# A change to a kernel

A Trainium2 kernel in Tile for eight cores. Each change is traced through the code before it is run; then its result is given, and at the end why.

## The inputs

From the reference program:

~~~python
kernel_name = 'mk_conv_attn_hybrid_d2_conv_nchw512_r2_e1adaa'
~~~

The reference program's inputs, by name, type and shape, before any split over the cores:

~~~text
x: bfloat16 [4, 256, 32, 32]
L0_conv_wk: bfloat16 [128, 256]
L0_conv_bk: bfloat16 [128]
L0_conv_wv: bfloat16 [128, 256]
L0_conv_bv: bfloat16 [128]
L0_conv_wq: bfloat16 [128, 256]
L0_conv_bq: bfloat16 [128]
L0_conv_wwg: bfloat16 [128, 128]
L0_conv_bn1_g: bfloat16 [128]
L0_conv_bn1_b: bfloat16 [128]
L0_conv_bn1_m: bfloat16 [128]
L0_conv_bn1_v: bfloat16 [128]
L0_conv_wout: bfloat16 [256, 128]
L0_conv_bout: bfloat16 [256]
L0_conv_bn2_g: bfloat16 [256]
L0_conv_bn2_b: bfloat16 [256]
L0_conv_bn2_m: bfloat16 [256]
L0_conv_bn2_v: bfloat16 [256]
L1_attn_w_qkv: bfloat16 [256, 768]
L1_attn_w_out: bfloat16 [256, 256]
L1_attn_b_out: bfloat16 [256]
L1_ffn_Wr: bfloat16 [256, 8]
L1_ffn_W1: bfloat16 [8, 256, 1024]
L1_ffn_b1: bfloat16 [8, 1024]
L1_ffn_W2: bfloat16 [8, 1024, 256]
L1_ffn_b2: bfloat16 [8, 256]
~~~

## The kernel

This version passes the check below.

~~~python
import numpy as np
import ml_dtypes
import concourse.bass as bass
from concourse import mybir
from concourse.kernels.custom_comms.operand import get_peer_info
from concourse.libnrt import PhysicalAddress, logical_to_physical_core_id
BF = mybir.dt.bfloat16
F32 = mybir.dt.float32
F32R = mybir.dt.float32r
I32 = mybir.dt.int32
I16 = mybir.dt.int16
U32 = mybir.dt.uint32
AF = mybir.ActivationFunctionType
ALU = mybir.AluOpType
AX = mybir.AxisListType
ET = mybir.EngineType
def input_shard_spec():
    return {"x": (("core_a", "core_b"), None, None, None)}
def kernel(tc, ins, outs):
    nc = tc.nc
    out = outs[0]
    mm = nc.tensor.matmul
    V_, A_, G_ = nc.vector, nc.scalar, nc.gpsimd
    cst = np.zeros((128, 532), dtype=np.float32)
    cst[:, 0:128] = np.eye(128)
    cst[:, 128:256] = np.triu(np.ones((128, 128)), 1)
    cst[:, 256:384] = np.eye(128) - 1.0 / 256.0
    cst[:, 384:512] = -1.0 / 256.0
    cst[:, 512:520] = 1.0 / 256.0
    cst[:, 520:528] = np.arange(8)[None, :]
    cst[:, 528:532] = np.kron(np.eye(4), np.ones((32, 1)))
    cst_d = nc.inline_tensor(cst.astype(ml_dtypes.bfloat16), name="cst_table")
    with (
        tc.sbuf_pool(name="cp", bufs=1) as cp,
        tc.sbuf_pool(name="wp", bufs=1) as wp,
        tc.psum_pool(name="pp", bufs=1) as psum,
        tc.manual_schedule(engines={ET.PE, ET.DVE, ET.Activation, ET.Pool}),
    ):
        names = iter(range(10 ** 6))
        def bank(b, shape=(128, 512), dtype=F32):
            return psum.tile(list(shape), dtype, name=f"b{b}_{next(names)}", offset=2048 * b)
        xf = ins["x"][0].rearrange("(g p) h w -> p g (h w)", p=128)
        xb = cp.tile([128, 2, 1024], BF, name="xb")
        cstt = cp.tile([128, 532], BF, name="cstt")
        wkvq = cp.tile([128, 3, 256], BF, name="wkvq")
        pra = cp.tile([2, 128], BF, name="pra")
        bkr = cp.tile([1, 128], BF, name="bkr")
        prb = cp.tile([16, 128], BF, name="prb")
        prc = cp.tile([80, 128], BF, name="prc")
        wout = cp.tile([128, 2, 128], BF, name="wout")
        wwg = cp.tile([128, 128], BF, name="wwg")
        wqkv = cp.tile([128, 2, 768], BF, name="wqkv")
        awo = cp.tile([128, 2, 256], BF, name="awo")
        wr = cp.tile([128, 2, 8], BF, name="wr")
        def row(k, n=1):
            return ins[k][:].rearrange("(g p) -> g p", g=n)
        nc.sync.dma_start(out=wkvq[:, 2], in_=ins["L0_conv_wq"][:, :])
        nc.scalar.dma_start(out=cstt[:, 0:128], in_=cst_d[:, 0:128])
        G_.dma_start(out=pra[1:2, :], in_=row("L0_conv_bq"))
        nc.sync.dma_start(out=xb[:, :, 0:512], in_=xf[:, :, 0:512])
        nc.scalar.dma_start(out=xb[:, :, 512:1024], in_=xf[:, :, 512:1024])
        G_.dma_start(out=wkvq[:, 1], in_=ins["L0_conv_wv"][:, :])
        nc.scalar.dma_start(out=wqkv[:], in_=ins["L1_attn_w_qkv"][:, :].rearrange("(g p) f -> p g f", p=128))
        nc.sync.dma_start(out=pra[0:1, :], in_=row("L0_conv_bv"))
        G_.dma_start(out=wkvq[:, 0], in_=ins["L0_conv_wk"][:, :])
        nc.sync.dma_start(out=bkr[:], in_=row("L0_conv_bk"))
        G_.dma_start(out=cstt[:, 128:532], in_=cst_d[:, 128:532])
        rows = {"bn1_v": (3, 1), "bn2_v": (12, 2), "bn1_g": (0, 1), "bn2_g": (6, 2), "bn1_b": (1, 1), "bn1_m": (2, 1),
                "bout": (4, 2), "bn2_b": (8, 2), "bn2_m": (10, 2)}
        for k, (r, n) in rows.items():
            eng = G_ if k in ("bn1_b", "bn1_m", "bout") else nc.sync
            eng.dma_start(out=prb[r:r + n, :], in_=row("L0_conv_" + k, n))
        nc.sync.dma_start(out=prb[14:16, :], in_=row("L1_attn_b_out", 2))
        nc.sync.dma_start(out=wout[:], in_=ins["L0_conv_wout"][:, :].rearrange("(g p) c -> p g c", p=128))
        G_.dma_start(out=wwg[:], in_=ins["L0_conv_wwg"][:, :])
        nc.sync.dma_start(out=wr[:], in_=ins["L1_ffn_Wr"][:, :].rearrange("(g p) f -> p g f", p=128))
        nc.sync.dma_start(out=prc[0:64, :], in_=ins["L1_ffn_b1"][:, :].rearrange("e (m p) -> (e m) p", p=128))
        nc.sync.dma_start(out=awo[:], in_=ins["L1_attn_w_out"][:, :].rearrange("(g p) f -> p g f", p=128))
        nc.sync.dma_start(out=prc[64:80, :], in_=ins["L1_ffn_b2"][:, :].rearrange("e (c p) -> (e c) p", p=128))
        A_.preload_act_table_set("natural_log_exp_and_others")
        ident = cstt[:, 0:128]
        tri = cstt[:, 128:256]
        cen = cstt[:, 256:384]
        neg = cstt[:, 384:512]
        inv256 = cstt[:, 512:513]
        iota8 = cstt[:, 520:528]
        heads = cstt[:, 528:532]
        iota2 = cp.tile([128, 1024], I16, name="iota2")
        G_.iota(iota2[:], [[2, 1024]], base=0, channel_multiplier=0, allow_small_or_imprecise_dtypes=True)
        hb_pool = G_.partition_id() % 2
        onesb = cp.tile([128, 128], BF, name="onesb")
        V_.memset(onesb[:], 1.0)
        xg = [cp.tile([128, 1536], BF, name=f"xg{k}") for k in range(2)]
        for k in range(2):
            V_.memset(xg[k][:, 1024:1536], 0.0)
        hb_dve = V_.partition_id() % 2
        eps5 = cp.tile([128, 1], F32, name="eps5")
        V_.memset(eps5[:], 1e-5)
        ln16 = cp.tile([128, 1], F32, name="ln16")
        V_.memset(ln16[:], -float(np.log(16.0)))
        yes = [cp.tile([128, 2, 512], BF, name=f"ye{i}") for i in range(2)]
        for y_ in yes:
            V_.memset(y_[:], 0.0)
        W1 = wp.tile([128, 8, 2, 1024], BF, name="W1")
        W2 = wp.tile([128, 8, 8, 256], BF, name="W2")
        every = [[wp.tile([128, 8, 256], BF, name=f"every{c}{h}") for h in range(2)] for c in range(2)]
        tb = cp.tile([128, 2, 1024], BF, name="tb")
        tbo = cp.tile([128, 2, 512], BF, name="tbo")
        wc = cp.tile([128, 2, 768], BF, name="wc")
        wrc = cp.tile([128, 2, 2, 8], BF, name="wrc")
        prf = cp.tile([128, 96], F32, name="prf")
        bvq = cp.tile([128, 2], F32, name="bvq")
        QT = cp.tile([128, 2, 512], BF, name="QT")
        KT = cp.tile([128, 2, 1024], BF, name="KT")
        KTs = cp.tile([128, 256], BF, name="KTs")
        Vt = cp.tile([128, 8, 256], BF, name="Vt")
        OT = cp.tile([128, 2, 512], BF, name="OT")
        t2 = [cp.tile([128, 512], BF, name=f"t2{c}") for c in range(2)]
        sq2 = [cp.tile([128, 512], BF, name=f"sq2{c}") for c in range(2)]
        with (
            tc.sbuf_pool(name="s1p", bufs=1) as sp,
            tc.sbuf_pool(name="s1e", bufs=8) as ep,
            tc.sbuf_pool(name="atp", bufs=14) as ap_,
            tc.sbuf_pool(name="ato", bufs=1) as ao_,
        ):
            psw = bank(7)
            for i in range(8):
                mm(psw[:], lhsT=onesb[:], rhs=xg[0][:, 1024:1536], start=True, stop=True)
            identr = sp.tile([128, 128], F32R, name="identr")
            G_.tensor_copy(identr[:], ident)
            wT = sp.tile([128, 3, 256], BF, name="wT")
            def wtrans(i, b):
                pt = bank(b, (128, 256), BF)
                for g in range(2):
                    nc.tensor.transpose(pt[:, g * 128:(g + 1) * 128], wkvq[:, i, g * 128:(g + 1) * 128], ident)
                V_.tensor_copy(wT[:, i], pt[:])
            vr = sp.tile([128, 1024], F32R, name="vr")
            qr = sp.tile([128, 1024], F32R, name="qr")
            def proj(i, s, b):
                pq = bank(b)
                for g in range(2):
                    mm(pq[:], lhsT=wT[:, i, g * 128:(g + 1) * 128], rhs=xb[:, g, s * 512:(s + 1) * 512], start=(g == 0), stop=(g == 1))
                return pq
            wtrans(2, 6)
            psb = bank(4, (128, 2), BF)
            nc.tensor.transpose(psb[:], pra[:], ident[0:2, 0:2])
            V_.tensor_copy(bvq[:], psb[:])
            wtrans(1, 7)
            pq0 = proj(2, 0, 0)
            A_.activation(qr[:, 0:512], pq0[:], AF.Identity, bias=bvq[:, 1:2])
            pq1 = proj(2, 1, 1)
            V_.tensor_scalar(qr[:, 512:1024], pq1[:], bvq[:, 1:2], None, op0=ALU.add)
            pv0 = proj(1, 0, 2)
            A_.activation(vr[:, 0:512], pv0[:], AF.Identity, bias=bvq[:, 0:1])
            wtrans(0, 5)
            pv1 = proj(1, 1, 3)
            A_.activation(vr[:, 512:1024], pv1[:], AF.Identity, bias=bvq[:, 0:1])
            kT = sp.tile([128, 8, 128], F32, name="kT")
            Sb = [4, 0, 2]
            Es, rzs = {}, {}
            Ss = {}
            def smm(nb):
                S = Ss[nb] = bank(Sb[nb % 3], (128, 1024))
                for s in range(2):
                    sl = slice(s * 512, s * 512 + 512)
                    mm(S[:, sl], lhsT=vr[:, nb * 128:(nb + 1) * 128], rhs=qr[:, sl], start=True, stop=True)
            def sexp(nb):
                nm = ep.tile([128, 1], F32, name="nm")
                V_.tensor_reduce(nm[:], Ss[nb][:], axis=AX.X, op=ALU.max, negate=True)
                E = ap_.tile([128, 1024], BF, tag="P", name="E")
                Z = ep.tile([128, 1], F32, name="Z")
                A_.activation(E[:], Ss[nb][:], AF.Exp, bias=nm[:], accum_out=Z[:])
                Es[nb] = (E, Z)
            def norm1(nb, eng=G_):
                rz = ep.tile([128, 1], F32, name="rz")
                V_.reciprocal(rz[:], Es[nb][1][:])
                ks = ep.tile([128, 128], BF, name="ks")
                eng.tensor_scalar(ks[:], kT[:, nb], rz[:], None, op0=ALU.mult)
                rzs[nb] = ks
            pks = {}
            def kproj(hf):
                pk = pks[hf] = bank(6 + hf, (128, 4, 128))
                mm(pk[:], lhsT=onesb[0:1, :], rhs=bkr[:].unsqueeze(1).to_broadcast([1, 4, 128]), start=True, stop=False)
                for j in range(4):
                    nb = hf * 4 + j
                    for g in range(2):
                        mm(pk[:, j], lhsT=xb[:, g, nb * 128:(nb + 1) * 128], rhs=wT[:, 0, g * 128:(g + 1) * 128], start=False, stop=(j == 3 and g == 1))
            def kcopy(hf):
                A_.copy(kT[:, hf * 4:hf * 4 + 4].rearrange("p a b -> p (a b)"), pks[hf][:].rearrange("p a b -> p (a b)"))
            def av1(nb):
                for s in range(2):
                    mm(pav[s][:], lhsT=rzs[nb][:], rhs=Es[nb][0][:, s * 512:(s + 1) * 512], start=(nb == 0), stop=(nb == 7))
            sv = cp.tile([128, 3], F32, name="sv")
            s1 = cp.tile([128, 1], F32, name="s1")
            s2 = cp.tile([128, 2], F32, name="s2")
            u = cp.tile([128, 1], F32, name="u")
            ub = cp.tile([128, 1], BF, name="ub")
            wos = sp.tile([128, 2, 128], BF, name="wos")
            wosT = sp.tile([128, 256], BF, name="wosT")
            woT = sp.tile([128, 256], BF, name="woT")
            wcmb = sp.tile([128, 256], BF, name="wcmb")
            bet0 = sp.tile([128, 2], F32, name="bet0")
            beta = sp.tile([128, 2], F32, name="beta")
            def prep1a():
                pp = bank(6, (128, 16), BF)
                nc.tensor.transpose(pp[:], prb[:], ident[0:16, 0:16])
                V_.tensor_copy(prf[:, 0:16], pp[:])
                G_.tensor_copy(sv[:, 0:1], prf[:, 3:4])
                G_.tensor_copy(sv[:, 1:3], prf[:, 12:14])
            def wload():
                G_.tensor_copy(W1[:, :, 0, 0:1], prf[:, 0:8].unsqueeze(2))
                G_.tensor_copy(W2[:, :, 0, 0:1], prf[:, 0:8].unsqueeze(2))
                for e in range(8):
                    nc.sync.dma_start(out=W1[:, e], in_=ins["L1_ffn_W1"][e].rearrange("(k p) h -> p k h", p=128))
                    nc.sync.dma_start(out=W2[:, e], in_=ins["L1_ffn_W2"][e].rearrange("(m p) c -> p m c", p=128))
            def prep1b():
                A_.activation(sv[:], sv[:], AF.Ln, bias=eps5[:])
                A_.activation(sv[:], sv[:], AF.Exp, scale=-0.5)
            def prep1c():
                V_.tensor_mul(s2[:], sv[:, 1:3], prf[:, 6:8])
                V_.tensor_mul(s1[:], sv[:, 0:1], prf[:, 0:1])
            def prep1d(g):
                G_.tensor_scalar(wos[:, g], wout[:, g], s2[:, g:g + 1], None, op0=ALU.mult)
            def prep1e():
                G_.tensor_mul(u[:], prf[:, 2:3], s1[:])
                G_.tensor_sub(ub[:], prf[:, 1:2], u[:])
                G_.tensor_sub(bet0[:], prf[:, 4:6], prf[:, 10:12])
                G_.tensor_mul(bet0[:], bet0[:], s2[:])
                G_.tensor_add(bet0[:], bet0[:], prf[:, 8:10])
            def centre(g, b, o, w, pt=None, q=0):
                pt = pt or bank(b)
                for k in range(2):
                    mm(pt[:, q:q + w], lhsT=(cen if k == g else neg), rhs=wqkv[:, k, o:o + w], start=(k == 0), stop=(k == 1))
                return pt
            smm(0)
            smm(1)
            pcv = bank(7)
            for g in range(2):
                centre(g, 7, 512, 256, pcv, g * 256)
            smm(2)
            kproj(0)
            A_.copy(wc[:, :, 512:768], pcv[:].rearrange("p (g f) -> p g f", g=2))
            sexp(0)
            kcopy(0)
            kproj(1)
            sexp(1)
            kcopy(1)
            smm(3)
            norm1(0)
            sexp(2)
            prep1a()
            pav = [bank(6), bank(7)]
            smm(4)
            av1(0)
            norm1(1)
            sexp(3)
            prep1b()
            smm(5)
            av1(1)
            norm1(2)
            wload()
            sexp(4)
            prep1c()
            smm(6)
            av1(2)
            norm1(3)
            prep1d(0)
            sexp(5)
            smm(7)
            av1(3)
            norm1(4)
            prep1d(1)
            sexp(6)
            av1(4)
            norm1(5)
            prep1e()
            sexp(7)
            po = {}
            def residual(s):
                for g in range(2):
                    po[s, g] = bank(2 * s + g)
                    mm(po[s, g][:], lhsT=ident, rhs=xb[:, g, s * 512:(s + 1) * 512], start=True, stop=False)
            residual(1)
            av1(5)
            pp = bank(4, (128, 256), BF)
            for g in range(2):
                nc.tensor.transpose(pp[:, g * 128:(g + 1) * 128], wos[:, g], ident)
            norm1(6, V_)
            V_.tensor_scalar(woT[:], pp[:], s1[:], None, op0=ALU.mult)
            V_.tensor_copy(wosT[:], pp[:])
            pc = bank(5)
            mm(pc[:, 0:256], lhsT=wwg[:], rhs=woT[:], start=True, stop=True)
            for g in range(2):
                mm(pc[:, 256 + g:257 + g], lhsT=wosT[:, g * 128:(g + 1) * 128], rhs=ub[:], start=True, stop=True)
            norm1(7, V_)
            V_.tensor_copy(wcmb[:], pc[:, 0:256])
            av1(6)
            residual(0)
            av1(7)
            V_.tensor_add(beta[:], pc[:, 256:258], bet0[:])
            c0 = centre(0, 4, 0, 512)
            av = [sp.tile([128, 512], BF, name=f"av{s}") for s in range(2)]
            A_.copy(av[0][:], pav[0][:])
            V_.tensor_copy(av[1][:], pav[1][:])
            sq = sp.tile([128, 2, 1024], BF, name="sq")
            for s in range(2):
                for g in range(2):
                    mm(po[s, g][:], lhsT=wcmb[:, g * 128:(g + 1) * 128], rhs=av[s][:], start=False, stop=True)
            A_.copy(wc[:, 0, 0:512], c0[:])
            c1 = centre(1, 5, 0, 512)
            h0, h1 = slice(0, 512), slice(512, 1024)
            A_.activation(tb[:, 0, h0], po[0, 0][:], AF.Relu, bias=beta[:, 0:1])
            V_.tensor_scalar(tb[:, 1, h0], po[0, 1][:], beta[:, 1:2], 0.0, op0=ALU.add, op1=ALU.max)
            A_.activation(tb[:, 0, h1], po[1, 0][:], AF.Relu, bias=beta[:, 0:1])
            A_.activation(tb[:, 1, h1], po[1, 1][:], AF.Relu, bias=beta[:, 1:2])
            V_.tensor_mul(sq[:, :, h0], tb[:, :, h0], tb[:, :, h0])
            G_.tensor_copy(tbo[:], tb[:, :, bass.ds(hb_pool * 512, 512)])
            V_.tensor_mul(sq[:, :, h1], tb[:, :, h1], tb[:, :, h1])
            A_.copy(wc[:, 1, 0:512], c1[:])
            st = [bank(0, (128, 8)), bank(1, (128, 8))]
            rt = sp.tile([128, 8], F32, name="rt")
            rtr = sp.tile([128, 8], F32R, name="rtr")
            rtf = rtr[:].bitcast(F32)
            m2 = sp.tile([128, 8], F32, name="m2")
            def stats(i, src, s):
                for b in range(4 * s, 4 * s + 4):
                    for k in range(2):
                        mm(st[i][:, b:b + 1], lhsT=src[:, k, b * 128:(b + 1) * 128], rhs=inv256, start=(k == 0), stop=(k == 1))
            def kproj2(g, s, b):
                pk = bank(b)
                for k in range(2):
                    mm(pk[:], lhsT=wc[:, k, 256 + g * 128:256 + (g + 1) * 128], rhs=tb[:, k, s * 512:(s + 1) * 512], start=(k == 0), stop=(k == 1))
                return pk
            def qproj(g, b):
                pq = bank(b)
                for k in range(2):
                    mm(pq[:], lhsT=wc[:, k, g * 128:(g + 1) * 128], rhs=tbo[:, k], start=(k == 0), stop=(k == 1))
                return pq
            stats(0, tb, 0)
            stats(1, sq, 0)
            stats(0, tb, 1)
            stats(1, sq, 1)
            A_.activation(m2[:], st[0][:], AF.Square)
            V_.tensor_sub(rt[:], st[1][:], m2[:])
            V_.tensor_scalar(rt[:], rt[:], 0.0, None, op0=ALU.max)
            Ku = sp.tile([128, 1024], F32, name="Ku")
            Ku1 = sp.tile([128, 1024], F32, name="Ku1")
            Qu = sp.tile([128, 2, 512], F32, name="Qu")
            A_.activation(rt[:], rt[:], AF.Ln, bias=eps5[:])
            A_.activation(rtr[:], rt[:], AF.Exp, scale=-0.5)
            rt16 = cp.tile([128, 2], F32, name="rt16")
            A_.activation(rt16[:], rt[:, 0:2], AF.Exp, scale=-0.5, bias=ln16[:])
            pq0 = qproj(0, 4)
            V_.tensor_copy(Qu[:, 0], pq0[:])
            rto = sp.tile([128, 4], F32R, name="rto")
            V_.tensor_copy(rto[:], rtr[:, bass.ds(hb_dve * 4, 4)])
            pk0 = [kproj2(0, 0, 6), None]
            A_.copy(KT[:, 0, 0:256], pk0[0][:, 0:256])
            A_.copy(Ku[:, 256:512], pk0[0][:, 256:512])
            def qscale(b):
                qrep = bank(b)
                for b in range(4):
                    mm(qrep[:, b * 128:(b + 1) * 128], lhsT=rto[:, b:b + 1].to_broadcast([128, 128]), rhs=identr[:], start=True, stop=True)
                return qrep
            pk0[1] = kproj2(0, 1, 7)
            A_.copy(Ku[:, 512:1024], pk0[1][:])
            qrep = qscale(1)
            pk1 = [kproj2(1, 0, 0), None]
            A_.copy(Ku1[:, 0:512], pk1[0][:])
            V_.tensor_mul(QT[:, 0], Qu[:, 0], qrep[:])
            def krep(b):
                rep_ = bank(b, (128, 1024))
                for b in range(8):
                    mm(rep_[:, b * 128:(b + 1) * 128], lhsT=rtr[:, b:b + 1].to_broadcast([128, 128]), rhs=identr[:], start=True, stop=True)
                return rep_
            krs = []
            def k0scale():
                krs.append(krep(6))
                V_.tensor_mul(KT[:, 0, 256:1024], Ku[:, 256:1024], krs[0][:, 256:1024])
            def q1():
                pq = qproj(1, 1)
                V_.tensor_copy(Qu[:, 1], pq[:])
                qrep = qscale(0)
                V_.tensor_mul(QT[:, 1], Qu[:, 1], qrep[:])
            def prep5(b):
                pp = bank(b, (128, 80), BF)
                nc.tensor.transpose(pp[:], prc[:], ident[0:80, 0:80])
                V_.tensor_copy(prf[:, 16:96], pp[:])
            def prep6(b):
                pc = bank(b, (128, 16))
                for g in range(2):
                    for k in range(2):
                        mm(pc[:, g * 8:8 + g * 8], lhsT=(cen if k == g else neg), rhs=wr[:, k], start=(k == 0), stop=(k == 1))
                pcv = pc[:].rearrange("p (g e) -> p g e", g=2)
                V_.tensor_copy(wrc[:, :, 0], pcv)
                V_.tensor_tensor(wrc[:, :, 1], pcv, wrc[:, :, 0], op=ALU.subtract)
            def kg1():
                pk1[1] = kproj2(1, 1, 1)
                V_.tensor_copy(Ku1[:, 512:1024], pk1[1][:])
            def k1scale():
                V_.tensor_mul(KT[:, 1], Ku1[:], krs[0][:])
                V_.tensor_mul(KTs[:], KT[:, 0, 0:256], krs[0][:, 0:256])
            def vstep(v, b):
                pv = bank(b, (128, 2, 256))
                for j in range(2):
                    for k in range(2):
                        mm(pv[:, j], lhsT=tb[:, k, (2 * v + j) * 128:(2 * v + j + 1) * 128], rhs=wc[:, k, 512:768], start=(k == 0), stop=(k == 1))
                V_.tensor_tensor(Vt[:, 2 * v:2 * v + 2], pv[:], rtf[:, 2 * v:2 * v + 2].unsqueeze(2).to_broadcast([128, 2, 256]), op=ALU.mult)
            for c in range(2):
                for h in range(2):
                    G_.memset(every[c][h][:, 1:8], 0.0)
            its = [(g, jb) for g in range(2) for jb in range(8)]
            Ps, acc = {}, {}
            slots = iter([4, 2] * 3 + [4, 6, 2] * 20)
            def scores(it):
                g, jb = it
                for pr in range(2):
                    S = bank(next(slots), (128, 2, 512))
                    for j in range(2):
                        h = pr * 2 + j
                        mm(S[:, j], lhsT=KT[32 * h:32 * h + 32, g, jb * 128:(jb + 1) * 128], rhs=QT[32 * h:32 * h + 32, g], start=True, stop=True)
                    P = ap_.tile([128, 2, 512], BF, tag="P", name="P")
                    A_.activation(P[:], S[:], AF.Exp, scale=(rt16[:, jb:jb + 1] if it in its[:2] else 1.0 / 16.0))
                    Ps[it, pr] = P
            def avs(it, prs=(0, 1)):
                g, jb = it
                if jb == 0 and 0 in prs:
                    acc[g] = [bank(0), bank(1)]
                a = acc[g]
                hh = [h for pr in prs for h in (2 * pr, 2 * pr + 1)]
                for h in hh:
                    mm(a[1][32 * h:32 * h + 32], lhsT=onesb[:, 0:32], rhs=Ps[it, h // 2][:, h % 2], start=(jb == 0), stop=(jb == 7), tile_position=(0, 32 * h))
                for h in hh:
                    mm(a[0][32 * h:32 * h + 32], lhsT=Vt[:, jb, g * 128 + 32 * h:g * 128 + 32 * h + 32], rhs=Ps[it, h // 2][:, h % 2], start=(jb == 0), stop=(jb == 7), tile_position=(0, 32 * h))
                if jb < 7 and prs[-1] == 1:
                    for t in a:
                        mm(t[:], lhsT=xg[0][:, 1024:1152], rhs=xg[0][:, 1024:1536], start=False, stop=False)
            rd = [ao_.tile([128, 512], F32, name=f"rd{g}") for g in range(2)]
            nu = ao_.tile([128, 512], F32, name="nu")
            dn = ao_.tile([128, 512], F32, name="dn")
            LIMIT = 60.0
            bnd = ao_.tile([128, 2, 2], F32, name="bnd")
            bprod = ao_.tile([128, 2], F32, name="bprod")
            bprb = ao_.tile([128, 2], BF, name="bprb")
            bmax = ao_.tile([1, 1], F32, name="bmax")
            flag = ao_.tile([1, 1], I32, name="flag")
            def bound_a():
                G_.tensor_copy(KT[:, 0, 0:256], KTs[:])
                for i, t, n in ((0, QT, 512), (1, KT, 1024)):
                    src, w = sq[:, :, 0:n], n
                    V_.tensor_scalar(src.bitcast(I16), t[:].bitcast(I16), 0x7FFF, None, op0=ALU.bitwise_and)
                    while w > 128:
                        w //= 2
                        V_.tensor_max(src[:, :, 0:w], src[:, :, 0:w], src[:, :, w:2 * w])
                    V_.tensor_reduce(bnd[:, i], src[:, :, 0:w], axis=AX.X, op=ALU.max)
                V_.tensor_mul(bprod[:], bnd[:, 0], bnd[:, 1])
                V_.tensor_copy(bprb[:], bprod[:])
            def bound_b():
                pb = bank(next(slots), (1, 8))
                for g in range(2):
                    mm(pb[:, 4 * g:4 * g + 4], lhsT=bprb[:, g:g + 1], rhs=heads, start=True, stop=True)
                V_.tensor_reduce(bmax[:], pb[:], axis=AX.X, op=ALU.max)
                V_.tensor_scalar(flag[:], bmax[:], 16.0 * LIMIT, None, op0=ALU.is_gt)
            def norm_g0():
                V_.tensor_copy(dn[:], acc[0][1][:])
                V_.tensor_copy(nu[:], acc[0][0][:])
                V_.reciprocal(rd[0][:], dn[:])
                V_.tensor_mul(OT[:, 0], nu[:], rd[0][:])
            def exact_attention():
                QTf = QT[:].rearrange("p g n -> p (g n)")
                KTf = KT[:].rearrange("p g n -> p (g n)")
                OTf = OT[:].rearrange("p g n -> p (g n)")
                with tc.For_i(0, 8, 1) as it:
                    g = it // 4
                    po_ = bank(by, (128, 128))
                    xq = ao_.tile([128, 128], BF, name="xq")
                    xk = ap_.tile([128, 1024], BF, tag="P", name="xk")
                    xv = ap_.tile([128, 8, 128], BF, tag="P", name="xv")
                    V_.tensor_copy(xq[:], QTf[:, bass.ds(it * 128, 128)])
                    V_.tensor_copy(xk[:], KTf[:, bass.ds(g * 1024, 1024)])
                    V_.tensor_copy(xv[:], Vt[:, :, bass.ds(g * 128, 128)])
                    for h in range(4):
                        hp = slice(32 * h, 32 * h + 32)
                        S = bank(bx, (128, 1024))
                        for s in range(2):
                            mm(S[:, s * 512:(s + 1) * 512], lhsT=xq[hp, :], rhs=xk[hp, s * 512:(s + 1) * 512], start=True, stop=True)
                        nm = ao_.tile([128, 1], F32, name="xnm")
                        V_.tensor_reduce(nm[:], S[:], axis=AX.X, op=ALU.max, negate=True)
                        V_.tensor_scalar(nm[:], nm[:], 1.0 / 16.0, None, op0=ALU.mult)
                        E = ap_.tile([128, 1024], BF, tag="P", name="xE")
                        Z = ao_.tile([128, 1], F32, name="xZ")
                        A_.activation(E[:], S[:], AF.Exp, scale=1.0 / 16.0, bias=nm[:], accum_out=Z[:])
                        V_.reciprocal(Z[:], Z[:])
                        V_.tensor_scalar(E[:], E[:], Z[:], None, op0=ALU.mult)
                        pt = bank(by + 1, (128, 8, 128), BF)
                        for j in range(8):
                            nc.tensor.transpose(pt[:, j], E[:, j * 128:(j + 1) * 128], ident)
                        EtT = ap_.tile([128, 8, 128], BF, tag="P", name="xT")
                        V_.tensor_copy(EtT[:], pt[:])
                        for j in range(8):
                            mm(po_[hp], lhsT=xv[:, j, 32 * h:32 * h + 32], rhs=EtT[:, j], start=(j == 0), stop=(j == 7), tile_position=(0, 32 * h))
                    V_.tensor_copy(OTf[:, bass.ds(it * 128, 128)], po_[:])
            scores(its[0])
            k0scale()
            vstep(0, 0)
            scores(its[1])
            kg1()
            k1scale()
            scores(its[2])
            vstep(1, 0)
            vstep(2, 1)
            scores(its[3])
            vstep(3, 0)
            scores(its[4])
            q1()
            prep5(1)
            prep6(0)
            pend = its[:5]
            def drain(n):
                while len(pend) > n:
                    p = pend.pop(0)
                    avs(p)
                    if p == (0, 7):
                        norm_g0()
            for i, it in enumerate(its[5:], 5):
                drain(max(4 - max(i - 6, 0), 2))
                scores(it)
                pend.append(it)
                if i == 5:
                    bound_a()
                if i == 8:
                    bound_b()
            drain(2)
            _, (fl,) = nc.values_load_multi_w_load_instructions(
                flag[0:1, :], engines=[ET.PE, ET.Activation, ET.DVE, ET.Pool, ET.SP], min_val=0, max_val=1, skip_runtime_bounds_check_because="a comparison gives 0 or 1")
            b0 = next(slots)
            po2 = [bank(b0), bank(b0 + 1)]
            bx, by = [b for b in (2, 4, 6) if b != b0]
            def outproj_a():
                for c in range(2):
                    mm(po2[c][:], lhsT=ident, rhs=tbo[:, c], start=True, stop=False)
                    mm(po2[c][:], lhsT=awo[:, 0, c * 128:(c + 1) * 128], rhs=OT[:, 0], start=False, stop=False)
            def outproj_b(s):
                sl = slice(s * 256, s * 256 + 256)
                for c in range(2):
                    mm(po2[c][:, sl], lhsT=awo[:, 1, c * 128:(c + 1) * 128], rhs=OT[:, 1, sl], start=False, stop=(s == 1))
            with tc.If(fl) as cmp:
                avs(its[-2])
                avs(its[-1])
                exact_attention()
                outproj_a()
                for s in range(2):
                    outproj_b(s)
            with cmp.Else():
                avs(its[-2])
                outproj_a()
                avs(its[-1], (0,))
                avs(its[-1], (1,))
                A_.activation(rd[1][:], acc[1][1][:], AF.Ln)
                for s in range(2):
                    sl = slice(s * 256, s * 256 + 256)
                    A_.activation(rd[1][:, sl], rd[1][:, sl], AF.Exp, scale=-1.0)
                    V_.tensor_mul(OT[:, 1, sl], acc[1][0][:, sl], rd[1][:, sl])
                    outproj_b(s)
            A_.activation(t2[0][:], po2[0][:], AF.Identity, bias=prf[:, 14:15])
            V_.tensor_scalar(t2[1][:], po2[1][:], prf[:, 15:16], None, op0=ALU.add)
            A_.activation(sq2[0][:], t2[0][:], AF.Square)
            V_.tensor_mul(sq2[1][:], t2[1][:], t2[1][:])
        with tc.sbuf_pool(name="qp", bufs=1) as qp, tc.sbuf_pool(name="l2p", bufs=1) as lp:
            z2t = [qp.tile([128, 256], BF, name=f"z2t{c}") for c in range(4)]
            Pd = [qp.tile([128, 1024], BF, name=f"Pd{c}") for c in range(4)]
            yT = qp.tile([128, 2, 1536], BF, name="yT")
            G = [qp.tile([128, 2, 512], BF, name=f"G{i}") for i in range(4)]
            regs = qp.tile([128, 16], I32, name="regs")
            regsd = qp.tile([128, 16], I32, name="regsd")
            if True:
                def warm(t, n, w=512):
                    for _ in range(n):
                        mm(t[:, 0:w], lhsT=onesb[:], rhs=xg[0][:, 1024:1024 + w], start=True, stop=True)
                dummy = bank(0)
                warm(dummy, 6, 128)
                pl = bank(5, (128, 4, 8))
                for c in range(4):
                    n = 0
                    for k in range(2):
                        for hl in range(2):
                            mm(pl[:, c], lhsT=t2[k][:, c * 128:(c + 1) * 128], rhs=wrc[:, k, hl], start=(n == 0), stop=(n == 3))
                            n += 1
                ptr = bank(4, (128, 4, 256), BF)
                for c in range(4):
                    for k in range(2):
                        nc.tensor.transpose(ptr[:, c, k * 128:(k + 1) * 128], t2[k][:, c * 128:(c + 1) * 128], ident)
                st2 = bank(6, (128, 2, 4))
                for i, src in ((0, t2), (1, sq2)):
                    for c in range(4):
                        for k in range(2):
                            mm(st2[:, i, c:c + 1], lhsT=src[k][:, c * 128:(c + 1) * 128], rhs=inv256, start=(k == 0), stop=(k == 1))
                mx = lp.tile([128, 4, 8], F32, name="mx")
                ix = lp.tile([128, 4, 8], U32, name="ix")
                for c in range(4):
                    V_.max(mx[:, c], pl[:, c])
                for c in range(4):
                    V_.max_index(ix[:, c], mx[:, c], pl[:, c])
                oh = lp.tile([128, 2, 4, 8], BF, name="oh")
                gt = lp.tile([128, 2, 4, 8], BF, name="gt")
                i8 = iota8.unsqueeze(1).to_broadcast([128, 4, 8])
                for i in range(2):
                    V_.tensor_tensor(oh[:, i], i8, ix[:, :, i:i + 1].to_broadcast([128, 4, 8]), op=ALU.is_equal)
                for i in range(2):
                    V_.tensor_tensor(gt[:, i], i8, ix[:, :, i:i + 1].to_broadcast([128, 4, 8]), op=ALU.is_gt)
                sd = lp.tile([128, 2, 4, 8], BF, name="sd")
                V_.tensor_add(sd[:, 0], oh[:, 0], oh[:, 1])
                V_.tensor_add(gt[:, 0], gt[:, 0], gt[:, 1])
                pr = bank(7, (128, 4, 8))
                sel, lts = sd[:, 0], gt[:, 0]
                warm(dummy, 4, 128)
                prf_ = pr[:].rearrange("p a b -> p (a b)")
                for c in range(4):
                    mm(pr[:], lhsT=onesb[:], rhs=lts[:, c:c + 1].to_broadcast([128, 4, 8]), start=(c == 0), stop=False)
                for c in range(4):
                    mm(pr[:, c], lhsT=tri, rhs=sel[:, c], start=False, stop=(c == 3))
                    if c < 3:
                        mm(pr[:, c + 1:4], lhsT=onesb[:], rhs=sel[:, c:c + 1].to_broadcast([128, 3 - c, 8]), start=False, stop=False)
                pc = bank(5, (128, 2, 8))
                for i, src in ((0, sel), (1, lts)):
                    for c in range(4):
                        mm(pc[:, i], lhsT=onesb[:], rhs=src[:, c], start=(c == 0), stop=(c == 3))
                warm(dummy, 5)
                V_.tensor_sub(sd[:, 1], oh[:, 0], oh[:, 1])
                rs = lp.tile([128, 4], F32, name="rs")
                ed = lp.tile([128, 4], F32, name="ed")
                A_.activation(rs[:], st2[:, 0], AF.Square)
                V_.tensor_sub(rs[:], st2[:, 1], rs[:])
                V_.tensor_sub(ed[:], mx[:, :, 1], mx[:, :, 0])
                V_.tensor_scalar(rs[:], rs[:], 0.0, None, op0=ALU.max)
                A_.activation(rs[:], rs[:], AF.Ln, bias=eps5[:])
                A_.activation(rs[:], rs[:], AF.Exp, scale=-0.5)
                pp = lp.tile([128, 2, 4, 8], F32, name="pp")
                psd = lp.tile([128, 2, 4], F32, name="psd")
                V_.tensor_tensor(pp[:], sd[:], pr[:].unsqueeze(1).to_broadcast([128, 2, 4, 8]), op=ALU.mult)
                nb_ = lp.tile([128, 4], F32, name="nb")
                V_.scalar_tensor_tensor(nb_[:], in0=st2[:, 0], scalar=-1.0, in1=rs[:], op0=ALU.mult, op1=ALU.mult)
                V_.tensor_reduce(psd[:], pp[:], axis=AX.X, op=ALU.add)
                for c in (0, 1):
                    A_.activation(z2t[c][:], ptr[:, c], AF.Identity, scale=rs[:, c:c + 1], bias=nb_[:, c:c + 1])
                Pa = lp.tile([128, 3, 1024], I16, name="Pa")
                Pb = lp.tile([128, 2, 1024], BF, name="Pb")
                for c in (1, 2, 3):
                    A_.activation(Pa[:, c - 1], iota2[:], AF.Abs, scale=-1.0, bias=psd[:, 0, c:c + 1])
                V_.tensor_mul(ed[:], ed[:], rs[:])
                p2 = lp.tile([128, 2, 4], F32, name="p2")
                V_.tensor_add(p2[:, 0], psd[:, 0], psd[:, 1])
                V_.tensor_sub(p2[:, 1], psd[:, 0], psd[:, 1])
                pab = lp.tile([128, 4], F32, name="pab")
                V_.scalar_tensor_tensor(pab[:], in0=psd[:, 1], scalar=-1.0, in1=psd[:, 1], op0=ALU.mult, op1=ALU.max)
                px = [bank(i) for i in range(4)]
                A_.activation(ed[:], ed[:], AF.Exp)
                gwarm = lp.tile([128, 4], F32, name="gwarm")
                A_.activation(gwarm[:], ed[:], AF.Gelu)
                for i in range(2):
                    V_.tensor_scalar(Pb[:, i], iota2[:], p2[:, i, 0:1], None, op0=ALU.is_equal)
                V_.tensor_add(Pd[0][:], Pb[:, 0], Pb[:, 1])
                V_.tensor_scalar(regs[:, 0:8], pc[:, 0], 1.0, None, op0=ALU.max)
                V_.tensor_copy(regs[:, 8:16], pc[:, 1])
                def disp(c):
                    for i in range(4):
                        mm(px[i][:], lhsT=z2t[c][:, (i % 2) * 128:(i % 2) * 128 + 128], rhs=Pd[c][:, (i // 2) * 512:(i // 2) * 512 + 512], start=(c == 0), stop=(c == 3))
                disp(0)
                V_.tensor_scalar(Pd[1][:], Pa[:, 0], pab[:, 1:2], None, op0=ALU.is_equal)
                for c in (2, 3):
                    V_.tensor_scalar(z2t[c][:], ptr[:, c], rs[:, c:c + 1], nb_[:, c:c + 1], op0=ALU.mult, op1=ALU.add)
                disp(1)
                for c in (2, 3):
                    V_.tensor_scalar(Pd[c][:], Pa[:, c - 1], pab[:, c:c + 1], None, op0=ALU.is_equal)
                    disp(c)
                g01 = lp.tile([128, 2, 4], F32, name="g01")
                V_.tensor_scalar(g01[:, 0], ed[:], 1.0, None, op0=ALU.add)
                V_.reciprocal(g01[:, 0], g01[:, 0])
                V_.tensor_mul(g01[:, 1], ed[:], g01[:, 0])
                Pg = [lp.tile([128, 1024], BF, name=f"Pg{c}") for c in range(4)]
                def pgate(c):
                    Pg0 = lp.tile([128, 1024], BF, name="Pg_a")
                    Pg1 = lp.tile([128, 1024], BF, name="Pg_b")
                    yield lambda: V_.tensor_scalar(Pg0[:], iota2[:], p2[:, 0, c:c + 1], g01[:, 0, c:c + 1], op0=ALU.is_equal, op1=ALU.mult)
                    yield lambda: V_.tensor_scalar(Pg1[:], iota2[:], p2[:, 1, c:c + 1], g01[:, 1, c:c + 1], op0=ALU.is_equal, op1=ALU.mult)
                    yield lambda: V_.tensor_add(Pg[c][:], Pg0[:], Pg1[:])
                pieces = [f for c in range(4) for f in pgate(c)]
                pieces.pop(0)()
                pieces.pop(0)()
                for s in range(2):
                    A_.copy(xg[0][:, s * 512:(s + 1) * 512], px[2 * s][:])
                    V_.tensor_copy(xg[1][:, s * 512:(s + 1) * 512], px[2 * s + 1][:])
                V_.tensor_copy(regsd[:], regs[:])
            NOCHK = "counts and prefix sums of 1024 routed pairs lie in 0..1024"
            _, vals = nc.values_load_multi_w_load_instructions(
                regs[0:1, :], engines=[ET.PE, ET.Activation, ET.Pool], min_val=0, max_val=1024, skip_runtime_bounds_check_because=NOCHK)
            _, vald = nc.values_load_multi_w_load_instructions(
                regsd[0:1, :], engines=[ET.DVE], min_val=0, max_val=1024, skip_runtime_bounds_check_because=NOCHK)
            yS = [lp.tile([128, 2, 256], BF, name=f"yS{i}") for i in range(4)]
            with (
                tc.sbuf_pool(name="fp", bufs=2) as fp,
            ):
                srs, xes, hs = {}, {}, {}
                hbank = iter([4, 5, 6, 7] * 40)
                def setup(e):
                    srs[e] = {}
                    for nm_, eng, vv in (("pe", nc.tensor, vals), ("act", nc.scalar, vals), ("dve", nc.vector, vald)):
                        r = eng.shape_register(e)
                        eng.move_shape([r], [[(1, vv[e]), (1, 1), (1, 1), (1, 1)]])
                        srs[e][nm_] = r
                    hs[e] = [fp.tile([128, 512], BF, name=f"h{m}") for m in range(8)]
                def xload(e):
                    xes[e] = fp.tile([128, 2, 512], BF, name="xe", bufs=3)
                    for k in range(2):
                        V_.tensor_copy(xes[e][:, k], xg[k][:, bass.ds(vald[8 + e], 512)])
                def w1(e, m):
                    pe, act = srs[e]["pe"], srs[e]["act"]
                    ph = bank(next(hbank))
                    for k in range(2):
                        mm(ph[:].shape_from_register(pe), lhsT=W1[:, e, k, m * 128:(m + 1) * 128],
                           rhs=(xg[k][:, 0:512] if e == 0 else xes[e][:, k]).shape_from_register(pe), start=(k == 0), stop=(k == 1))
                    A_.activation(hs[e][m][:].shape_from_register(act), ph[:].shape_from_register(act), AF.Gelu, bias=prf[:, 16 + e * 8 + m:17 + e * 8 + m])
                pys = {}
                def w2(e, c, m):
                    pe, dv = srs[e]["pe"], srs[e]["dve"]
                    if m == 0:
                        pys[c] = bank(c)
                    py = pys[c]
                    mm(py[:].shape_from_register(pe), lhsT=W2[:, e, m, c * 128:(c + 1) * 128],
                       rhs=hs[e][m][:].shape_from_register(pe), start=(m == 0), stop=(m == 7))
                    if m == 7:
                        V_.tensor_scalar(yes[e % 2][:, c].shape_from_register(dv), py[:].shape_from_register(dv), prf[:, 80 + 2 * e + c:81 + 2 * e + c], None, op0=ALU.add)
                    if m == 7 and c == 1:
                        eng, vv = (G_, vals) if e < 6 else (V_, vald)
                        eng.tensor_copy(yT[:, :, bass.ds(vv[8 + e], 512)], yes[e % 2][:])
                def gfill(i):
                    pg = bank(next(hbank), (128, 2, 512), BF)
                    for j in range(2):
                        for c in range(4):
                            nc.tensor.transpose(pg[:, j, c * 128:(c + 1) * 128], Pg[c][:, (2 * i + j) * 128:(2 * i + j + 1) * 128], ident)
                    V_.tensor_copy(G[i][:], pg[:])
                setup(0)
                for m in range(8):
                    w1(0, m)
                xload(1)
                xload(2)
                for e in range(8):
                    if e < 7:
                        setup(e + 1)
                    if e + 2 < 8 and e:
                        xload(e + 2)
                    for m in range(8):
                        if e < 7:
                            w1(e + 1, m)
                        for q in (2 * m, 2 * m + 1):
                            w2(e, q // 8, q % 8)
                        if e < 4 and m in (1, 4, 6) and pieces:
                            pieces.pop(0)()
                        if (e, m) in ((4, 3), (5, 1), (5, 5), (6, 1)):
                            gfill({(4, 3): 0, (5, 1): 1, (5, 5): 2, (6, 1): 3}[e, m])
                for i in range(4):
                    pt = bank(next(hbank), (128, 2, 256), BF)
                    for j in range(2):
                        for c in range(2):
                            nc.tensor.transpose(pt[:, j, c * 128:(c + 1) * 128], yT[:, c, (2 * i + j) * 128:(2 * i + j + 1) * 128], ident)
                    if i % 2 == 0:
                        A_.copy(yS[i][:], pt[:])
                    else:
                        V_.tensor_copy(yS[i][:], pt[:])
                for h in range(2):
                    hs_ = slice(h * 256, h * 256 + 256)
                    for c in range(2):
                        pf = bank(c + 2 * h, (128, 256))
                        for i in range(8):
                            mm(pf[:], lhsT=yS[i // 2][:, i % 2, c * 128:(c + 1) * 128], rhs=G[i // 2][:, i % 2, hs_], start=(i == 0), stop=(i == 7))
                        V_.tensor_add(every[c][h][:, 0], pf[:], t2[c][:, hs_])
            ov = out[:, :, :, :].rearrange("b (g p) (s q h) w -> g q p b s (h w)", p=128, s=2, q=2)
            pieces = [(c, h) for h in range(2) for c in range(2)]
            theirs = [every[c][h][:, 1:8] for c, h in pieces]
            with tc.collective(replica_groups=[list(range(8))], shared_outs=theirs, sems=4) as cc:
                for arm in tc.SwitchCoreId([ET.Pool], n=128):
                    r = arm.logical % 8
                    base_core = arm.logical - r
                    def route(a, b):
                        return get_peer_info(PhysicalAddress.from_phys(logical_to_physical_core_id(a)), PhysicalAddress.from_phys(logical_to_physical_core_id(b)))
                    if r == 0:
                        cc.wait_entry_barrier(synchronizes=theirs)
                    for k, (c, h) in enumerate(pieces):
                        if r:
                            info = route(arm.logical, base_core)
                            cc.remote_dma(every[c][h][:, r], every[c][h][:, 0], remote_sem=cc.sems[k],
                                          pid=info.peer_pid, routing_id=info.peer_routing_id, dma_engine_mask=info.peer_dma_mask)
                        else:
                            tot = sum(bin(route(base_core + j, base_core).peer_dma_mask).count("1") for j in range(1, 8))
                            cc.wait_inc(cc.sems[k], tot, acquire=[every[c][h][:, 1:8]])
            for k, (c, h) in enumerate(pieces):
                for i in range(2):
                    (nc.sync, nc.scalar)[i].dma_start(out=ov[c, h][:, :, i], in_=every[c][h][:].rearrange("p (b s) f -> p b s f", s=2)[:, :, i])
~~~

## The check

Each version is built for the chip and then run in the instruction-level simulator with its race detector on. The run must end, and the outputs must be finite and agree with the reference within bounds. A version can fail by a data race, a semaphore race, a deadlock, NaN or inf, wrong values, a read of memory that it has not written, or a refusal by the build. The simulator fills memory that was never written with NaN and refuses most reads of bytes that still belong to an earlier tile. Tile gives a tile its slot at its first write; tiles of one tag take their slots in the order in which the code first writes them, while other ready work may be reordered; a deadlock over slots is found when the kernel is built. The race detector takes semaphore waits and drains, with what follows from them, as order. Queue order serves between TensorE's matmuls and transposes, except in the row-tile case below; on another engine it does not order a compute instruction's write after an earlier compute instruction's read, whatever the distance. It also counts as data races, when nothing orders them, two engines on one PSUM bank and 32-partition quadrant, reads included; two matmuls from different row tiles of one tiling mode into one bank and quadrant; and two Pool instructions in which different Q7 cores both read or both write the same 16 partitions, the cores being counted from each operand's start partition. A wait on an engine's compute instruction covers its earlier compute instructions. Most reads of SBUF or PSUM bytes last written under another tensor's name are refused, padding included.

## Change 1, to the kernel above

~~~diff
--- before.py
+++ after.py
@@ -378,9 +378,10 @@
                 krs.append(krep(6))
                 V_.tensor_mul(KT[:, 0, 256:1024], Ku[:, 256:1024], krs[0][:, 256:1024])
             def q1():
-                pq = qproj(1, 1)
+                b = next(slots)
+                pq = qproj(1, b)
                 V_.tensor_copy(Qu[:, 1], pq[:])
-                qrep = qscale(0)
+                qrep = qscale(b + 1)
                 V_.tensor_mul(QT[:, 1], Qu[:, 1], qrep[:])
             def prep5(b):
                 pp = bank(b, (128, 80), BF)
@@ -394,8 +395,8 @@
                 pcv = pc[:].rearrange("p (g e) -> p g e", g=2)
                 V_.tensor_copy(wrc[:, :, 0], pcv)
                 V_.tensor_tensor(wrc[:, :, 1], pcv, wrc[:, :, 0], op=ALU.subtract)
-            def kg1():
-                pk1[1] = kproj2(1, 1, 1)
+            def kg1(b):
+                pk1[1] = kproj2(1, 1, b)
                 V_.tensor_copy(Ku1[:, 512:1024], pk1[1][:])
             def k1scale():
                 V_.tensor_mul(KT[:, 1], Ku1[:], krs[0][:])
@@ -432,9 +433,9 @@
                     mm(a[1][32 * h:32 * h + 32], lhsT=onesb[:, 0:32], rhs=Ps[it, h // 2][:, h % 2], start=(jb == 0), stop=(jb == 7), tile_position=(0, 32 * h))
                 for h in hh:
                     mm(a[0][32 * h:32 * h + 32], lhsT=Vt[:, jb, g * 128 + 32 * h:g * 128 + 32 * h + 32], rhs=Ps[it, h // 2][:, h % 2], start=(jb == 0), stop=(jb == 7), tile_position=(0, 32 * h))
-                if jb < 7 and prs[-1] == 1:
-                    for t in a:
-                        mm(t[:], lhsT=xg[0][:, 1024:1152], rhs=xg[0][:, 1024:1536], start=False, stop=False)
+                if g == 1 and jb < 7:
+                    for h in range(4):
+                        mm(a[0][32 * h:32 * h + 32], lhsT=xg[0][:, 1024:1056], rhs=xg[0][:, 1024:1536], start=False, stop=False, tile_position=(0, 32 * h))
             rd = [ao_.tile([128, 512], F32, name=f"rd{g}") for g in range(2)]
             nu = ao_.tile([128, 512], F32, name="nu")
             dn = ao_.tile([128, 512], F32, name="dn")
@@ -504,31 +505,32 @@
             k0scale()
             vstep(0, 0)
             scores(its[1])
-            kg1()
+            vstep(1, 1)
+            scores(its[2])
+            vstep(2, 0)
+            vstep(3, 1)
+            scores(its[3])
+            kg1(0)
             k1scale()
-            scores(its[2])
-            vstep(1, 0)
-            vstep(2, 1)
-            scores(its[3])
-            vstep(3, 0)
-            scores(its[4])
-            q1()
-            prep5(1)
-            prep6(0)
-            pend = its[:5]
+            pend = its[:4]
             def drain(n):
                 while len(pend) > n:
                     p = pend.pop(0)
                     avs(p)
                     if p == (0, 7):
                         norm_g0()
-            for i, it in enumerate(its[5:], 5):
-                drain(max(4 - max(i - 6, 0), 2))
+            for i, it in enumerate(its[4:], 4):
+                drain(max(4 - max(i - 5, 0), 2))
                 scores(it)
                 pend.append(it)
-                if i == 5:
+                if i == 4:
+                    q1()
+                if i == 6:
+                    b = next(slots)
+                    prep5(b)
+                    prep6(b + 1)
                     bound_a()
-                if i == 8:
+                if i == 9:
                     bound_b()
             drain(2)
             _, (fl,) = nc.values_load_multi_w_load_instructions(
~~~

### Trace

1. The hunks, in order.
   - `q1` draws `b = next(slots)`, projects into bank b and builds the scale in bank b+1. Before, these were banks 1 and 0.
   - `kg1` takes its bank as an argument.
   - The filler matmul in `avs` now runs only for g = 1 with jb < 7, as four 32-column matmuls into `a[0]` only.
   - The lead-in is reordered: `vstep(1, 1)`, `scores(its[2])`, `vstep(2, 0)`, `vstep(3, 1)`, `scores(its[3])`, then `kg1(0)` and `k1scale()`. `pend` starts with four entries.
   - The loop starts at its[4]. `q1` runs at i = 4. `prep5` and `prep6` run on a drawn pair at i = 6, with `bound_a`. `bound_b` runs at i = 9.

2. `q1`, operands. `qproj(1, b)` makes a one-bank tile from `wc` and `tbo`, both written long before. `V_.tensor_copy(Qu[:, 1], pq[:])` reads it. `qscale(b + 1)` writes four 128-column pieces from `rto` and `identr`. Inside `qscale` the loop variable shadows the parameter only after `bank(b)` has been called. Drawn values are 2, 4 or 6, so b+1 is the other half of a pair. `tensor_mul(QT[:, 1], Qu[:, 1], qrep[:])` has one PSUM input, within the rule the Trainium skill gives for VectorE. The operands are legal.

3. When is QT[:, 1] first read? The first is scores of (1, 0), which is its[8]. `bound_a` at i = 6 also reads both halves of QT. `q1` is issued at i = 4, ahead of both, so the writer precedes each reader.

4. The filler. `lhsT=xg[0][:, 1024:1056]` is [128, 32] of zeros from the memset, and `rhs` is 512 zero columns. Output goes to `a[0][32*h:32*h+32]` with `tile_position=(0, 32*h)`, the same row tile and column tile as the real accumulation. `start=False` adds zero where the bits are set. The jb = 0 matmuls with `start=True` come before it in TensorE order, and for jb = 7 it is skipped. Dropping it for g = 0 removes only zeros. The values do not change.

5. Lead-in slots by hand. `slots = iter([4, 2] * 3 + [4, 6, 2] * 20)`, and each `scores` draws twice.
   - its[0]: 4, 2.
   - its[1]: 4, 2.
   - its[2]: 4, 2. That uses up the `[4, 2] * 3` prefix.
   - its[3]: 4, 6.
   - its[4]: 2, 4, then `q1`: 6 (bank 7 for the scale).
   No other call draws before its[4], since `k0scale`, `vstep` and `kg1` take fixed banks.

6. Who else holds banks 6 and 7 there? `krs.append(krep(6))` in `k0scale` makes a (128, 1024) F32 tile: 4096 bytes per partition, banks 6 and 7. Its readers are `V_.tensor_mul(KT[:, 0, 256:1024], Ku[:, 256:1024], krs[0][:, 256:1024])` at once, and in `k1scale` `V_.tensor_mul(KT[:, 1], Ku1[:], krs[0][:])` and `V_.tensor_mul(KTs[:], KT[:, 0, 0:256], krs[0][:, 0:256])`. Before the change `k1scale()` stood ahead of `scores(its[2])`, so the first draw of 6, in its[3], came after the last reader. Now `scores(its[3])` stands ahead of `k1scale()`.

7. Does its[3] really write bank 6 before the last read of `krs[0]`? For pr = 1, `S = bank(next(slots), (128, 2, 512))` is a new tile at offset 2048*6, covering 4096 bytes: exactly the bytes of the `krep` tile. Its first write is `mm(S[:, j], ...)` on TensorE. The `krep` tile is released only after all its accessors, `k1scale` included. So this first matmul has to wait for `k1scale` on VectorE.

8. Can `k1scale` run while that matmul waits? It reads all 1024 columns of `Ku1`. Columns 512:1024 are written only by `kg1`: `pk1[1] = kproj2(1, 1, b)` followed by `V_.tensor_copy(Ku1[:, 512:1024], pk1[1][:])`. The call is `kg1(0)`, placed after `scores(its[3])`. Its matmuls are on TensorE, and `tc.manual_schedule` lists `ET.PE`, so they stay behind the its[3] matmuls in TensorE's order. The Trainium skill's PSUM page adds that MATMULs start and complete in program order; only LDWEIGHTS may be pulled ahead.

9. The cycle: the S matmul at bank 6 (TensorE) waits for release of the `krep` tile; the release waits for `k1scale` (VectorE); `k1scale` waits for the copy into `Ku1`; the copy waits for `kproj2(1, 1, 0)` (TensorE); that stands behind the S matmul. No engine timing or choice of order among ready work breaks it, because both TensorE ends are fixed in one queue. If the first write were instead let through, `k1scale` would read bytes last written under the score tile's name, which the check refuses. The slot rule makes the wait the first thing met.

10. Remaining places in the lead-in. `vstep(1, 1)` reuses bank 1 after `qscale(1)`, whose reader `QT[:, 0]` was issued earlier. `vstep(2, 0)` follows `vstep(0, 0)`, whose read was issued right behind it. `vstep(3, 1)` follows `vstep(1, 1)`, and `kg1(0)` follows `vstep(2, 0)`, in the same way. These tiles are released by VectorE reads already queued, so none adds a cycle. `acc[0]` takes banks 0 and 1 at the first `avs`, at i = 5, after all of them.

11. Loop and tail. `drain(max(4 - max(i - 5, 0), 2))` gives 4 at i = 4 and 5, 3 at i = 6 and 2 from i = 7. Entries stay in order. `prep5(b)` and `prep6(b + 1)` use a drawn pair whose readers are issued with them. `bound_a` at i = 6 puts `KTs` into KT[:, 0, 0:256] after its[0] and its[1] have issued their reads, and `k1scale` wrote `KTs` earlier in the text. `bprb` comes before `bound_b` at i = 9. `b0` is still one of 2, 4, 6, so `bx, by` unpacks to two values. No further fault appears.

12. Weighing. The one fault is certain on every schedule: its[3] draws bank 6 while the `krep` tile in banks 6 and 7 still has readers that depend on later TensorE work. The forecast is a deadlock over the PSUM slot, found when the kernel is built. A refused read of the overwritten tile is the less likely form of the same fault.

Verdict before the run: it deadlocks (chance of passing: 3 in 100).

### Result

The version deadlocked.

~~~text
concourse.bass_interp.DeadlockException: Deadlock detected!
Tile b6_50_628 (needed by I-629, InstMatmult from kernel.py::422) is waiting for a slot of tag 'offset=12288 bytes=4096 bufs=1 align_bytes=32' of pool 'pp' (bufs=1); all of that tag's slots are held by b6_40_569.
If the tiles on a line above must be live at the same time, raise bufs= for their tag or give some of them another tag.
If tiles on the same bytes must be live at the same time, give one of them other bytes, for example with offset= or a larger ring window.
Core 0, ins I-630, InstMatmult from kernel.py::422 deadlocked waiting for instruction I-629, InstMatmult from kernel.py::422 to start in instruction I-630
Core 0, ins I-632, InstActivation from kernel.py::424 deadlocked waiting for instruction I-630, InstMatmult from kernel.py::422 to complete in instruction I-632
Core 0, ins I-632, InstActivation from kernel.py::424 deadlocked waiting for instruction I-629, InstMatmult from kernel.py::422 to complete in instruction I-632
Core 0, ins I-634, InstMatmult from kernel.py::332 deadlocked waiting for instruction I-630, InstMatmult from kernel.py::422 to start in instruction I-634
Core 0, ins I-635, InstMatmult from kernel.py::332 deadlocked waiting for instruction I-634, InstMatmult from kernel.py::332 to start in instruction I-635
Core 0, ins I-636, InstTensorCopy from kernel.py::400 deadlocked waiting for instruction I-635, InstMatmult from kernel.py::332 to complete in instruction I-636
Core 0, ins I-637, InstTensorTensor from kernel.py::402 deadlocked waiting for instruction I-636, InstTensorCopy from kernel.py::400 to complete in instruction I-637
Core 0, ins I-638, InstTensorTensor from kernel.py::403 deadlocked waiting for instruction I-637, InstTensorTensor from kernel.py::402 to start in instruction I-638
Core 0, ins I-640, InstMatmult from kernel.py::422 deadlocked waiting for instruction I-635, InstMatmult from kernel.py::332 to start in instruction I-640
[cut]
~~~

## Trying a fix

Steps 7 to 9 found this. The waiting tile b6_50_628 is the second score tile of its[3], at offset 12288 = 6 * 2048, and b6_40_569 is the `krep(6)` tile; I-629, I-635, I-636 and I-637 are links of step 9's cycle. A repair must keep bank 6 undrawn until `k1scale()` is issued; lengthening the prefix of `slots` keeps the new order.

~~~diff
--- before.py
+++ after.py
@@ -413,5 +413,5 @@
             its = [(g, jb) for g in range(2) for jb in range(8)]
             Ps, acc = {}, {}
-            slots = iter([4, 2] * 3 + [4, 6, 2] * 20)
+            slots = iter([4, 2] * 4 + [4, 6, 2] * 20)
             def scores(it):
                 g, jb = it
~~~

its[3] now draws 4 and 2, so the first draw of 6 falls in its[4], behind `kg1(0)` and `k1scale()`. `q1` then draws 2, the preparation pair is 6 and 7, `bound_b` draws 2, and `b0` becomes 4, which leaves 2 and 6 for `bx, by`. There are 36 draws against 68 entries. The remaining risk is a fault in the moved preparation or the narrower filler that the deadlock hid; none is visible. Chance of passing: 88 in 100.

The patched version passed the check.

The run confirms that the build orders everything and the check passes; the patched version was not run on a chip. The patch cures the fault and keeps every line of the change, giving up only the third bank pair for its[3]. "A repair must keep bank 6 undrawn until `k1scale()` is issued" is too strong: by step 9, placing only `kg1(0)` ahead of `scores(its[3])` would also open the circle.

## Why change 1 failed

The deciding rule is in the message: a slot of a bufs=1 tag is not given again until its holder is released, and `tc.manual_schedule` keeps TensorE from reaching past the matmul that waits for it. Before the change these lines were protected by their place: `kg1()` and `k1scale()` preceded `scores(its[2])`, while the first draw of 6 came in its[3].

On a chip. The build stops while the instructions are being ordered, so no program exists and nothing reaches a chip.

The trace in hindsight. The forecast of the trace was right, and steps 5 to 9 decided it. The doubt in step 9, whether the write waits or is let through and the old tile's bytes are then refused, is settled: it waits for the slot. Step 3 is wrong in calling the scores of its[8] the first read of `QT[:, 1]`: `bound_a` at i = 6 reads it earlier. Its conclusion stands, since `q1` is issued at i = 4. Steps 2 to 4, 10 and 11 found no further fault. The patched version, which differs only in the `slots` line, passes with the code of those places unchanged, though the draws after its[3] all fall on other banks.

To carry over. When a change moves the last reader of a PSUM tile later under a manual schedule, list every rotating bank draw in between, and check whether a draw on the tile's banks puts a matmul ahead of the matmuls that the last reader depends on.
